# A change to a kernel

A Trainium2 kernel in raw Bass. Each change is traced through the code before it is run; then its result is given, and at the end why.

## The inputs

From the reference program:

~~~python
kernel_name = 'mk_lm_tower_d1_tok_ids512_r4_4382d6'
~~~

The reference program's inputs, by name, type and shape:

~~~text
x: int32 [2, 1024]
L0_tok_emb_weight: float32 [125, 128]
L0_tok_conv_weight: float32 [128, 1, 2]
L0_attn_w_qkv: float32 [1536, 128]
L0_attn_u_qkv: float32 [128]
L0_attn_sigma_qkv: float32 []
L0_attn_w_out: float32 [128, 512]
L0_attn_b_out: float32 [128]
L0_attn_u_out: float32 [512]
L0_attn_sigma_out: float32 []
L0_attn_temperature: float32 []
L0_ffn_controller: float32 [128, 16, 4]
L0_ffn_f1: float32 [128, 16, 4, 32]
L0_ffn_f2: float32 [16, 4, 32, 128]
~~~

## The kernel

This version passes the check below. Parts that the changes do not touch are left out, as marked.

~~~python
import numpy as np
from contextlib import ExitStack
import concourse.bass as bass
from concourse import mybir
F32 = mybir.dt.float32
F32R = mybir.dt.float32r
BF16 = mybir.dt.bfloat16
I32 = mybir.dt.int32
ALU = mybir.AluOpType
ACT = mybir.ActivationFunctionType
AXX = mybir.AxisListType.X
P = 128
B, SEQ, D = 2, 1024, 128
VOCAB = 125
H, DH = 8, 64
NT = SEQ // P
TILES = B * NT
SPH = NT
SPB = H * SPH
CPH = NT // 2
CPB = H * CPH
CW = 2 * P
HALF = SEQ // 2
GROUP = 16
ES = 64
F = 32
PAIRS = B * SEQ // (2 * GROUP)
PPT = PAIRS // TILES
NK = ES * F // P
# ... lines 30 to 35 left out
def layer_kernel(nc, tok, emb, conv, w_pairs, w_twice, wv, wqkv_rows, u_cols, wo_pairs, wo_twice, wo_rows,
                 sigma_qkv, sigma_out, temperature, b_out, controller, f1, f2, out):
    with ExitStack() as ctx:
# ... lines 39 to 42 left out
        ps = ctx.enter_context(nc.psum_tensor("ps", [P, 8, 512], F32))
        SCORES, TRANS, PV_BANK, WORK = 0, 4, 6, 7
        top, gram_ps, gu_ps, sums_ps = ps[:, 2, 0:VOCAB], ps[:, 3, 0:P], ps[:, 3, 0:1], ps[:, 3, 0:2]
        v_ps, u2_ps, out_sums_ps = ps[:, TRANS, 0:1], ps[:, PV_BANK, 0:4], ps[:, WORK, 0:2]
        ident = sb("ident", [P, P])
# ... lines 48 to 53 left out
        powers = sb("powers", [P, 3 * NT + 1])
# ... lines 55 to 68 left out
        x2 = sb("x2", [P, TILES, D])
        x2t = sb("x2t", [P, B * SEQ])
# ... lines 71 to 77 left out
        v_all = sb("v_all", [P, NT, H, P], F32R)
        v_slot = sb("v_slot", [P, 2, NT, P], F32R)
# ... lines 80 to 83 left out
        pt_hi = sb("pt_hi", [P, 2, NT, CW], F32R)
        pt_lo = sb("pt_lo", [P, 2, NT, CW], F32R)
        arena = sb("arena", [P, 8 * SEQ])
        ctrl_sb = sb("ctrl_sb", [P, ES])
        f1_sb = sb("f1_sb", [P, ES * F])
        f2_sb = sb("f2_sb", [P, NK, D])
        group_max = sb("group_max", [P, PAIRS])
        probs_flat = probs[:, :, :].rearrange("p a b -> p (a b)")
        one_hot = [probs_flat[:, 2 * SEQ * b:2 * SEQ * b + SEQ + 1] for b in range(B)]
        x2_flat = x2[:, :, :].rearrange("p t d -> p (t d)")
        tok_sb = [x2_flat[:, SEQ * b:SEQ * (b + 1)].bitcast(I32) for b in range(B)]
        hidden = [probs_flat[:, SEQ * b:SEQ * (b + 1)].rearrange("p (k g) -> p k g", g=PAIRS) for b in range(B)]
        result = probs_flat[:, 2 * SEQ:4 * SEQ].rearrange("p (t d) -> p t d", d=D)
        perm = x2t[:, :].rearrange("p (j t) -> p j t", t=2 * GROUP)
# ... lines 98 to 101 left out
        x_hat = [arena[:, 4 * SEQ:5 * SEQ].rearrange("p (t d) -> p t d", d=D), x2[:, NT:TILES, :]]
# ... lines 103 to 105 left out
        inter_p = [a.rearrange("p (t j d) -> p t j d", j=PPT, d=D)
                   for a in (arena[:, 4 * SEQ:8 * SEQ], arena[:, 0:4 * SEQ])]
        v_flat = v_all[:, :, :, :].rearrange("p t h c -> p (t h c)").bitcast(F32)
        experts_of = [v_flat[:, 4 * SEQ * b:4 * SEQ * (b + 1)] for b in range(B)]
        taken = [a.rearrange("p (e g) -> p e g", g=PAIRS) for a in experts_of]
        inter_t = [a.rearrange("p (g e) -> p g e", e=ES) for a in experts_of]
# ... lines 112 to 115 left out
        tok_loaded = [sem(f"tok_loaded{b}") for b in range(B)]
# ... lines 117 to 152 left out
        work_read = sem("work_read")
# ... lines 154 to 165 left out
        o_done = sem("o_done")
        o_moved = [sem(f"o_moved{i}") for i in range(2)]
        o_summed = sem("o_summed")
        x2_done = sem("x2_done")
        x2t_mm = sem("x2t_mm")
        x2t_done = sem("x2t_done")
        perm_zero = sem("perm_zero")
        logit_mm = sem("logit_mm")
        choose = sem("choose")
        permt_mm = sem("permt_mm")
        chosen_done = sem("chosen_done")
        taken_mm = sem("taken_mm")
        taken_left = sem("taken_left")
        taken_right = sem("taken_right")
        hid_mm = sem("hid_mm")
        hid_left = sem("hid_left")
# ... lines 182 to 185 left out
        intp_mm = sem("intp_mm")
        intp_left = sem("intp_left")
        intp_right = sem("intp_right")
        res_mm = sem("res_mm")
        result_done = sem("result_done")
        stored = sem("stored")
        N_CONST = 15
        def wait_apart(engine, semaphore, value):
            engine.wait_ge(semaphore, value)
            engine.sem_inc(wait_passed, 1)
        SUM = {(1, 2): "s0", (1, 4): "s1"}
        QK = {(0, 3): "q0", (0, 5): "q1", (0, 7): "k0", (1, 1): "k1"}
        MID = {**QK, **SUM}
        FIRST = {(0, 1): "dk0", (0, 2): "dk1", (0, 4): "dq0", (0, 5): "dq1", (0, 6): "q0", (0, 7): "q1",
                 (1, 0): "k0", (1, 1): "k1"}
        SWITCH = {(0, 0): "x0", (0, 1): "x1", (0, 2): "q0", (0, 3): "q1", (0, 5): "k0", (0, 7): "k1",
                  (1, 0): "v0", (1, 1): "v1", (1, 3): "v2", (1, 5): "v3", (1, 6): "v4", (1, 7): "v5", **SUM}
        AGAIN = {(0, 0): "v6", (0, 1): "v7", **MID}
        LAST = {**SUM, (1, 3): "t0", (1, 5): "t1", (1, 7): "l0"}
        PAIR_WORK = [FIRST, MID, MID, SWITCH, AGAIN, MID, MID, LAST, {}]
        def order(work):
            return sorted(work)
        def highs(work):
            return [x for x in order(work) if work[x][0] in "dv"]
        def splits(work):
            return [x for x in order(work) if work[x][0] in "qk"]
        USES = [sum(len(w) for w in PAIR_WORK[:i]) for i in range(9)]
        HIGHS = [sum(len(highs(w)) for w in PAIR_WORK[:i]) for i in range(9)]
        NORMS = [(0, 4), (4, 8), (8, 16), (0, 8), (8, 12), (12, 16)]
        TILES_BEFORE = [sum(b - a for a, b in NORMS[:g]) for g in range(len(NORMS))]
        LAST_OUTPUTS = [(0, 0, WORK), (1, 0, TRANS), (0, 1, TRANS + 1), (1, 1, WORK)]
# ... lines 217 to 242 stand in the diff
                "p (j d) -> p j d", d=D)
        EMBED_BANKS = (0, 1, 2, WORK)
        FIRST_HEAD = {"dk0": WORK, "dk1": TRANS, "dq0": 2, "dq1": TRANS + 1}
        FIRST_VALUES = [PV_BANK, TRANS, TRANS + 1, PV_BANK, TRANS, TRANS + 1, PV_BANK, WORK]
        class Pair:
            def __init__(self, i, p=0):
                self.work, self.b, self.i = PAIR_WORK[i], i // 4, i
                self.index = p + i
                self.step0 = 2 * SPH * p + 2 * SPH * i
                self.chunk0 = 2 * CPH * p + 2 * CPH * i
                self.head_pair = p + i % 4
                self.head = 2 * p + 2 * (i % 4)
                self.uses = len(MID) * p + USES[i]
                self.highs = HIGHS[i]
                self.slot_loads = 16 * p + 16 * i
            def use(self, k, t):
                return self.uses + order(self.work).index((k, t)) + 1
            def use_of(self, kind):
                return self.use(*next(x for x in self.work if self.work[x] == kind))
            def high(self, k, t):
                return self.highs + highs(self.work).index((k, t)) + 1
            def split(self, k, t):
                return 4 * self.index + splits(self.work).index((k, t)) + 1
        def run_pairs(engine, pair_body):
            for first in (0, 4):
                pair_body(Pair(first))
                with engine.Fori(0, 2) as p:
                    pair_body(Pair(first + 1, p))
                pair_body(Pair(first + 3))
        block = ctx.enter_context(nc.Block())
        @block.gpsimd
        def _(pool):
# ... lines 275 to 280 left out
            const(pool.memset(ident[:, :], 0.0))
# ... lines 282 to 288 left out
            const(pool.memset(powers[:, 0:2 * NT], -0.5))
            const(pool.memset(powers[:, 2 * NT:3 * NT], 0.5))
            const(pool.memset(powers[:, 3 * NT:3 * NT + 1], -1.0))
            pool.wait_ge(const_ready, count[0])
            for m, fill in ((ident, 1.0), (ident_b, 1.0), (neg_diag, NEG), (neg_block, NEG)):
# ... lines 294 to 305 left out
            pool.tensor_tensor(norm_sb[:, 26:27], norm_sb[:, 24:25], powers[:, 2 * NT:2 * NT + 1],
                               ALU.pow).then_inc(setup_pool, 1)
            pool.wait_ge(setup_dve, SETUP_OUT)
            pool.tensor_tensor(norm_sb[:, 27:28], norm_sb[:, 25:26], powers[:, 2 * NT:2 * NT + 1],
                               ALU.pow).then_inc(setup_pool, 1)
            def add_bias(b):
                pool.wait_ge(xhat_done, NT * (b + 1))
                pool.tensor_tensor(h_sb[:, b * NT:(b + 1) * NT, :], h_sb[:, b * NT:(b + 1) * NT, :],
                                   b_sb[:, :].unsqueeze(1).broadcast_to([P, NT, D]), ALU.add).then_inc(bias_added, 1)
            def clear_choices(b):
                pool.memset(perm[:, b * PAIRS // 2:(b + 1) * PAIRS // 2, :], 0.0).then_inc(perm_zero, 1)
            def split_qk(pair, k, t):
# ... lines 318 to 321 left out
                high = pair_qk[:, which, 0, c * HALF:(c + 1) * HALF]
                low = pair_qk[:, which, 1, c * HALF:(c + 1) * HALF]
                wait_apart(pool, work_read, pair.use(k, t))
# ... lines 325 to 327 left out
            def divide(pair):
                for k in range(2):
                    for t in range(SPH):
                        split_qk(pair, k, t)
                        wait_apart(pool, exp_done, pair.step0 + k * SPH + t + 1)
                        pool.tensor_tensor(inv_sum[:, t % 4:t % 4 + 1], row_sum[:, t % 4:t % 4 + 1],
                                           powers[:, 3 * NT:3 * NT + 1], ALU.pow).then_inc(recip_done, 1)
# ... lines 335 to 341 left out
                        if k == 1 and t < 2 and pair.i > 0:
# ... lines 343 to 345 left out
                            half = slice(t * HALF, (t + 1) * HALF)
                            pool.tensor_tensor(o_pair[:, 0, half], o_pair[:, 0, half], o_pair[:, 1, half],
# ... lines 348 to 358 left out
            pool.wait_ge(logit_mm, 1)
            clear_choices(1)
        @block.sync
        def _(sp):
# ... lines 363 to 370 left out
            def head_part(k, which):
                rows = slice(DH * k, DH * (k + 1))
                for part in range(2):
                    half = slice(DH * part, DH * (part + 1))
                    for dst, w, low in ((q_st, 0, part), (k_hi, 1, 0), (k_lo, 1, 1)):
                        if w == which:
                            sp.dma_start(dst[half, k, :].bitcast(F32), pair_qk[rows, w, low, :]
# ... lines 378 to 396 left out
            sp.dma_start(f2_sb[:, :, :], f2).then_inc(ffn_loaded, 16)
# ... lines 398 to 402 left out
            def pair_loads(pair):
# ... lines 404 to 406 left out
                if pair.i == 4:
                    wait_apart(sp, work_read, pair.use_of("v7"))
                    wait_apart(sp, pv_done, pair.chunk0 - CPH)
                    head_v(0, 0)
                if pair.i > 0:
                    wait_apart(sp, pv_done, pair.chunk0)
                    head_v(pair.head + 1, 1)
                    wait_apart(sp, o_done, pair.chunk0)
                    move_output(1)
                if pair.i < 7:
# ... lines 417 to 426 left out
                    wait_apart(sp, o_done, pair.chunk0 + CPH)
# ... lines 428 to 435 left out
        def _(pe):
# ... lines 437 to 463 left out
            for t in range(NT):
                pe.wait_ge(xhat_done, t + 1)
                ins = pe.transpose(ps[:, 5 + t // 4, (t % 4) * P:(t % 4 + 1) * P], x_hat[0][:, t, :], ident[:, :])
# ... lines 467 to 470 left out
            def project_qk(kind):
                which, c = "qk".index(kind[0]), int(kind[1])
                return pe.matmul(ps[:, WORK, :], w_slot[:, which, :], xt[:, c * HALF:(c + 1) * HALF],
                                 start=True, stop=True)
            def project_twice(kind, k, bank):
                which, c = "qk".index(kind[1]), int(kind[2])
                return pe.matmul(ps[:, bank, :], twice_sb[:, which, k, :], xt[:, c * HALF:(c + 1) * HALF], start=True, stop=True)
# ... lines 478 to 492 left out
            def first_values(t):
                for i in (2 * t, 2 * t + 1):
# ... lines 495 to 502 left out
                    if i == 7:
                        pe.wait_ge(work_read, 2)
                    project_values(i, FIRST_VALUES[i]).then_inc(v_mm, 1)
            def scores(pair, k, t):
                n = pair.step0 + k * SPH + t
                if pair.i == 0:
                    if k == 0 and t == 0:
                        pe.wait_ge(first_lo, 3)
                    if k == 1 and t in (0, 4):
                        pe.wait_ge(work_read, pair.use_of("dq1" if t else "dq0"))
                elif t == 0:
# ... lines 514 to 518 left out
                for c in (1 - own, own):
                    bank = ps[:, SCORES + 2 * (t % 2) + c, :]
                    q = q_st[:, k, t * P:(t + 1) * P]
                    half = slice(c * HALF, (c + 1) * HALF)
                    pe.matmul(bank, q, k_hi[:, k, half], start=True, stop=False)
                    ins = pe.matmul(bank, q, k_lo[:, k, half], start=False, stop=c != own or not by_pe)
# ... lines 525 to 529 left out
            def transposes(n, t, a, bank, begins):
# ... lines 531 to 535 left out
                for q in range(4):
                    col = (4 * a + q) * P
                    ins = pe.transpose(ps[:, bank, q * P:(q + 1) * P],
                                       probs[:, (t - T_LAG) % 4, col:col + P], ident[:, :])
                ins.then_inc(pt_ready, 1)
            def values(chunk, c_local, slot, slot_loads, quarter, begins, direct):
                if quarter == 0:
                    pe.wait_ge(lo_done, 4 * chunk + 4)
                    if not begins:
                        pe.wait_ge(o_done, chunk)
                    if begins:
                        pe.wait_ge(v_lo_done, 2 * NT)
                    if c_local == 0 and not direct:
                        pe.wait_ge(vs_loaded[slot], slot_loads)
                for jt in (2 * quarter, 2 * quarter + 1):
                    for src in (pt_hi, pt_lo):
                        ins = pe.matmul(ps[:, PV_BANK, 0:CW], v_slot[:, slot, jt, :], src[:, c_local % 2, jt, :],
                                        start=jt == 0 and src is pt_hi, stop=jt == NT - 1 and src is pt_lo)
                if quarter == 3:
                    ins.then_inc(pv_done, 1)
            def lagging(pair, k, t, drain=False):
                n = pair.step0 + k * SPH + t
                fresh = pair.i == 0 and k == 0
                tr = not (fresh and t < T_LAG) and not (drain and t >= T_LAG)
                late = t - PV_LAG - (t % 2 == 0)
                pv = not (fresh and late < 0) and not (drain and late >= 0)
# ... lines 562 to 566 left out
                for half in range(2):
                    if tr:
                        transposes(n, t, half, transposes_bank(t, half, drain),
                                   (fresh and t == T_LAG) or (drain and t > 0))
# ... lines 571 to 576 left out
                for half in range(2):
                    if pv:
                        values(chunk, c_local, slot, pair.slot_loads, half + (2 if t % 2 == 0 else 0),
                               fresh and t == PV_LAG, pair.i == 0 and (k, late) >= (0, 0))
            def expert_logits(b, bank):
                x2_pairs = x2t[:, :].rearrange("p (j u t) -> p j u t", u=2, t=GROUP)
                for u in range(2):
                    ins = pe.matmul(ps[u * ES:(u + 1) * ES, bank, :], ctrl_sb[:, :],
                                    x2_pairs[:, b * PAIRS // 2:(b + 1) * PAIRS // 2, u, :], start=True, stop=True)
                return ins
# ... lines 587 to 592 left out
            def work(pair, k, t):
# ... lines 594 to 596 left out
                if pair.i > 0 or pair.use(k, t) > 1:
                    pe.wait_ge(work_read, pair.use(k, t) - 1)
# ... lines 599 to 604 left out
                elif kind[0] == "d":
                    if kind == "dk0":
                        pe.wait_ge(setup_dve, SETUP_OUT)
                    if kind == "dq0":
                        pe.wait_ge(v_lo_done, 2 * NT)
                    ins = project_twice(kind, 1, WORK)
                elif kind[0] == "v":
                    ins = project_values(int(kind[1]), WORK)
                elif kind[0] in "xt":
                    c = int(kind[1])
                    if kind[0] == "x":
                        pe.wait_ge(xhat_done, 2 * NT)
                    else:
                        pe.wait_ge(x2_done, 4 * c + 4)
                    for j in range(4 * c, 4 * c + 4):
                        src = x_hat[1][:, j, :] if kind[0] == "x" else x2[:, j, :]
                        ins = pe.transpose(ps[:, WORK, j % 4 * P:(j % 4 + 1) * P], src, ident[:, :])
                elif kind == "l0":
                    pe.wait_ge(ffn_loaded, 48)
                    pe.wait_ge(x2t_done, 2)
                    ins = expert_logits(0, WORK)
# ... lines 626 to 630 left out
                ins.then_inc(work_mm, 1)
            def pair_steps(pair):
                for k in range(2):
                    for t in range(SPH):
                        scores(pair, k, t)
                        lagging(pair, k, t)
            run_pairs(pe, pair_steps)
            drain = Pair(8)
            def last_output(i):
                head, c, bank = LAST_OUTPUTS[i]
                pe.wait_ge(o_done, B * CPB - (1 - head) * CPH - (2 if c == 0 else 0))
                if i in (0, 3):
                    pe.wait_ge(work_read, drain.uses + i // 3)
                else:
                    pe.wait_ge(lo_done, 2 * (B * SPB - 2))
                project_output(o_slot[:, head, :], wo_last[:, head, :], c, bank).then_inc(work_mm, 1)
            for t in range(T_LAG):
                lagging(drain, 0, t, drain=True)
            last_output(0)
            last_output(1)
            for t in range(T_LAG, PV_LAG):
                lagging(drain, 0, t, drain=True)
            last_output(2)
            last_output(3)
            def choice_transposes(b):
                pe.wait_ge(choose, 4 * (b + 1))
                for t in range(NT):
                    i = NT * b + t
                    ins = pe.transpose(ps[:, CHOICE_BANKS[b][t // 4], t % 4 * P:(t % 4 + 1) * P],
                                       x2t[:, i * P:(i + 1) * P], ident[:, :])
# ... lines 661 to 692 stand in the diff
                        ins.then_inc(hid_mm, 1)
            def second_product(b, half):
                if b == 0:
                    pe.wait_ge(hid_left, half + 1)
# ... lines 697 to 708 stand in the diff
                pe.wait_ge(int_left, 2 * n + 2)
# ... lines 710 to 717 stand in the diff
                        ins = pe.transpose(ps[:, ROW_BANKS[n] + side, j * P:(j + 1) * P],
                                           inter_t[b][:, first:first + 2, :].rearrange("p u e -> p (u e)"), ident[:, :])
                    ins.then_inc(intp_mm, 1)
            def results(n):
                b, g = ROWS[n]
                pe.wait_ge(intp_left, n + 1)
                pe.wait_ge(intp_right, n + 1)
                if n >= 2:
                    pe.wait_ge(result_done, n - 1)
                for side in range(2):
                    t = 2 * g + side
                    for j in range(PPT):
                        ins = pe.matmul(ps[32 * j:32 * (j + 1), RESULT_BANK + n % 2, side * D:(side + 1) * D],
                                        perm[:, PPT * (NT * b + t) + j, :], inter_p[b][:, t, j, :],
                                        start=True, stop=True, tile_position=(0, 32 * j))
# ... lines 733 to 763 stand in the diff
        @block.scalar
        def _(act):
            act.dma_start(u_sb[:, :], u_cols).then_inc(u_loaded, 16)
            for i, x in enumerate((sigma_qkv, sigma_out, temperature)):
                act.dma_start(sig[:, i:i + 1], x.partition_broadcast(P)).then_inc(sig_loaded, 16)
            def embedded(c):
                act.wait_ge(h_mm, c + 1)
                act.activation(h_sb[:, 4 * c:4 * c + 4, :], ps[:, EMBED_BANKS[c], :].rearrange("p (t d) -> p t d", d=D),
                               ACT.Relu).then_inc(h_ready, 1)
            act.wait_ge(sig_loaded, 48)
            act.activation(norm_sb[:, 28:29], sig[:, 2:3], ACT.Exp).then_inc(setup_act, 1)
            act.wait_ge(setup_pe, 2)
            act.activation(gram_sb, gram_ps, ACT.Copy).then_inc(setup_act, 1)
            act.wait_ge(setup_pe, 3)
            act.activation(norm_sb[:, 0:1], gu_ps, ACT.Copy).then_inc(setup_act, 1)
            for c in range(4):
                embedded(c)
            act.wait_ge(setup_pe, 4)
            act.activation(norm_sb[:, 12:13], v_ps, ACT.Copy).then_inc(setup_act, 1)
            for c in range(2):
                act.wait_ge(xt_mm, c + 1)
                act.activation(xt[:, c * HALF:(c + 1) * HALF], ps[:, 5 + c, :], ACT.Copy).then_inc(xt_done, 1)
            q_scale, v_scale = norm_sb[:, 31:32], norm_sb[:, 29:30]
            def high_twice(kind, k, bank):
                half = slice(int(kind[2]) * HALF, (int(kind[2]) + 1) * HALF)
                if kind[1] == "q":
                    return act.activation(q_st[:, k, half], ps[:, bank, :], ACT.Copy, scale=q_scale)
                return act.activation(k_hi[:, k, half], ps[:, bank, :], ACT.Copy)
            def whole_qk(kind):
                which, c = "qk".index(kind[0]), int(kind[1])
                dst = pair_qk[:, which, 1, c * HALF:(c + 1) * HALF]
                if which == 0:
                    return act.activation(dst, ps[:, WORK, :], ACT.Copy, scale=q_scale)
                return act.activation(dst, ps[:, WORK, :], ACT.Copy)
            def high_values(t, bank):
                return act.activation(v_all[:, t, :, 0:DH], ps[:, bank, :].rearrange("p (h c) -> p h c", c=DH),
                                      ACT.Copy, scale=v_scale)
# ... lines 801 to 806 left out
            act.activation(norm_sb[:, 14:18], u2_ps, ACT.Copy).then_inc(setup_act, 1)
            def first_values(t):
                for i in (2 * t, 2 * t + 1):
                    act.wait_ge(v_mm, i + 1)
                    bank = ps[:, FIRST_VALUES[i], :].rearrange("p (h c) -> p h c", c=DH)
                    act.activation(v_slot[:, 0:2, i, 0:DH], bank[:, 0:2, :], ACT.Copy, scale=v_scale
                                   ).then_inc(v_hi_done, 1)
                    act.activation(v_all[:, i, 2:H, 0:DH], bank[:, 2:H, :], ACT.Copy, scale=v_scale
                                   ).then_inc(v_hi_done, 1)
            def work(pair, k, t):
# ... lines 817 to 820 left out
                if kind[0] in "qk":
                    if kind == "q0" and pair.i > 0:
                        act.wait_ge(qk_loaded[1], 6 * pair.slot_loads)
                    whole_qk(kind).then_inc(work_read, 1)
                elif kind[0] == "d":
                    high_twice(kind, 1, WORK).then_inc(work_hi, 1)
                elif kind[0] == "v":
# ... lines 828 to 830 left out
                else:
                    c = int(kind[1])
                    dst, done, before = (xt, xt_done, 2) if kind[0] == "x" else (x2t, x2t_done, 0)
                    act.activation(dst[:, c * HALF:(c + 1) * HALF], ps[:, WORK, :], ACT.Copy).then_inc(done, 1)
                    act.wait_ge(done, before + c + 1)
                    act.sem_inc(work_read, 1)
            def lagging(pair, k, t, drain=False):
                n = pair.step0 + k * SPH + t
                fresh = pair.i == 0 and k == 0
                idle = (fresh and t < T_LAG) or (drain and t >= T_LAG)
                m_local = (t - T_LAG) % SPH
                for a in range(2):
# ... lines 843 to 848 left out
                    act.activation(dst, ps[:, transposes_bank(t, a, drain), :].rearrange("p (j c) -> p j c", c=P),
                                   ACT.Copy).then_inc(hi_done, 1)
            def output(pair, k, t, drain=False):
                c_local = (t - PV_LAG - 1) // 2
                if t % 2 or (pair.i == 0 and k == 0 and c_local < 0) or (drain and c_local >= 0):
# ... lines 854 to 859 left out
                act.activation(o_slot[:, slot, cols], ps[:, PV_BANK, 0:CW], ACT.Copy).then_inc(o_done, 1)
# ... lines 861 to 876 left out
                            exponentials(pair, k, t)
                        work(pair, k, t)
                        output(pair, k, t)
                        if not first:
                            exponentials(pair, k, t)
            run_pairs(act, pair_steps)
            for t in range(PV_LAG):
                lagging(Pair(8), 0, t, drain=True)
                output(Pair(8), 0, t, drain=True)
            act.wait_ge(vs_loaded[1], 16 * 7)
            def take_copy(b, r, j):
                act.wait_ge(taken_mm, PPT * (2 * b + r) + j + 1)
                act.activation(*take_parts(b, r, j), ACT.Copy).then_inc(taken_left, 1)
            def choice_copy(b, half):
                act.wait_ge(permt_mm, 2 * b + half + 1)
                act.activation(*choice_parts(b, half), ACT.Copy).then_inc(chosen_done, 1)
            def rectify(b, half):
                act.wait_ge(hid_mm, 2 * b + half + 1)
                act.activation(*hidden_parts(b, half), ACT.Relu).then_inc(hid_left, 1)
            def inter_copies(b, half):
                act.wait_ge(int_mm, 2 * b + half + 1)
                for q in range(2):
                    act.activation(*inter_parts(b, half, q), ACT.Copy).then_inc(int_left, 1)
            def row_copy(n):
                act.wait_ge(intp_mm, 2 * n + 1)
                act.activation(*row_parts(n, 0), ACT.Copy).then_inc(intp_left, 1)
            choice_copy(0, 0)
            choice_copy(0, 1)
            for j in range(PPT):
# ... lines 906 to 931 stand in the diff
            count = [0]
            def link(ins):
                count[0] += 1
                ins.then_inc(setup_dve, 1)
                dve.wait_ge(setup_dve, count[0])
            link(dve.memset(qs[:, :], 0.0))
            link(dve.memset(table[:, :, :], 0.0))
            dve.wait_ge(emb_loaded, 16)
            link(dve.tensor_reduce(qs[0:VOCAB, 0:1], emb_sb[0:VOCAB, :], AXX, ALU.max, apply_absolute_value=True))
            dve.wait_ge(const_ready, N_CONST)
            link(dve.tensor_scalar(quant[0:VOCAB, 0:VOCAB], ident[0:VOCAB, 0:VOCAB], qs[0:VOCAB, 0:1], None, ALU.mult))
            assert count[0] == SETUP_DIAG
            def scale(i):
                link(dve.tensor_scalar(qs[0:VOCAB, 3 + i:4 + i], qs[0:VOCAB, 1 + i:2 + i], 1.0 / QMAX, None, ALU.mult))
                link(dve.reciprocal(qs[0:VOCAB, 5 + i:6 + i], qs[0:VOCAB, 3 + i:4 + i]))
            def quantise(w, q, i):
                link(dve.tensor_scalar(q, w, qs[0:VOCAB, 5 + i:6 + i], ROUND, ALU.mult, ALU.add))
                link(dve.tensor_scalar(q, q, ROUND, qs[0:VOCAB, 3 + i:4 + i], ALU.subtract, ALU.mult))
                link(dve.tensor_tensor(q, q, w, ALU.subtract))
                link(dve.tensor_tensor(q, w, q, ALU.add))
            conv_flat = conv_sb[0:VOCAB, :, :].rearrange("p k d -> p (k d)")
            dve.wait_ge(conv_loaded, 16)
            link(dve.tensor_reduce(qs[0:VOCAB, 2:3], conv_flat, AXX, ALU.max, apply_absolute_value=True))
            scale(1)
            quantise(conv_flat, quant[0:VOCAB, D:3 * D], 1)
            def rows_of(b):
                dve.wait_ge(tok_loaded[b], 16)
                dve.wait_ge(const_ready, N_CONST)
                dve.memset(one_hot[b][:, 0:1], 0.0).then_inc(one_hot_ready, 1)
# ... lines 961 to 1006 left out
            def low_twice(kind, k, bank):
                half = slice(int(kind[2]) * HALF, (int(kind[2]) + 1) * HALF)
                if kind[1] == "q":
                    low = q_st[DH:P, k, half]
                    return dve.scalar_tensor_tensor(low, ps[DH:P, bank, :], q_scale[DH:P, :], low.bitcast(F32),
                                                    ALU.mult, ALU.subtract)
                return dve.tensor_tensor(k_lo[:, k, half], ps[:, bank, :], k_hi[:, k, half].bitcast(F32), ALU.subtract)
# ... lines 1014 to 1055 left out
            def of_batch(a, b):
                return a[:, b * PAIRS // 2:(b + 1) * PAIRS // 2]
            logit = logits.rearrange("p (j t) -> p j t", t=GROUP)
            def break_ties(b, bank):
                return dve.tensor_tensor(of_batch(logit, b), ps[:, bank, :].rearrange("p (j t) -> p j t", t=GROUP),
                                         tie[:, :].unsqueeze(1).broadcast_to([P, PAIRS // 2, GROUP]), ALU.add)
            def largest(b):
                dve.tensor_reduce(of_batch(group_max, b), of_batch(logit, b), AXX, ALU.max).then_inc(choose, 1)
            def choices(b):
                dve.wait_ge(choose, 4 * b + 2)
                dve.wait_ge(perm_zero, b + 1)
                for u in range(2):
                    rows = slice(u * ES, (u + 1) * ES)
                    dve.tensor_tensor(of_batch(perm[rows, :, u * GROUP:(u + 1) * GROUP], b),
                                      of_batch(logit[rows, :, :], b),
                                      of_batch(group_max[rows, :], b).unsqueeze(2).broadcast_to(
                                          [ES, PAIRS // 2, GROUP]), ALU.is_equal).then_inc(choose, 1)
            def spread_norm(b, first, k, t):
                if k == 0 and 2 <= t < 6:
                    if t == 2 and first:
                        dve.wait_ge(h_ready, 4)
                    for i in (2 * (t - 2), 2 * (t - 2) + 1):
                        tile_statistics(b * NT + i)
                elif k == 0 and t == 6:
                    variances(2 if first else 3)
                elif k == 1 and 1 <= t < 5:
                    if t == 1:
                        dve.wait_ge(rstd_done, 3 if first else 4)
                    for i in (2 * (t - 1), 2 * (t - 1) + 1):
                        if first:
                            normalise_tile(b * NT + i, x_hat[1][:, i, :], xhat_done)
                        else:
                            normalise_tile(b * NT + i, x2[:, b * NT + i, :], x2_done)
            def add_output(first, bank):
                tiles = slice(first, first + 4)
                dve.scalar_tensor_tensor(h_sb[:, tiles, :], ps[:, bank, :].rearrange("p (t d) -> p t d", d=D),
                                         o_scale, h_sb[:, tiles, :], ALU.mult, ALU.add).then_inc(work_read, 1)
            def work(pair, k, t):
# ... lines 1094 to 1096 left out
                if kind[0] == "s":
                    dve.wait_ge(work_mm, pair.use(k, t))
                    add_output((pair.i - 1) // 4 * NT + 4 * int(kind[1]), WORK)
                    return
                if kind == "l0":
                    dve.wait_ge(qk_loaded[1], 6 * 16 * 7)
                    dve.wait_ge(work_mm, pair.use(k, t))
                    break_ties(0, WORK).then_inc(work_read, 1)
                    return
                dve.wait_ge(work_hi, pair.high(k, t))
                if kind[0] == "d":
                    low_twice(kind, 1, WORK).then_inc(work_read, 1)
                    return
                low_values(int(kind[1]), WORK).then_inc(work_read, 1)
            def lagging(pair, k, t, drain=False):
                n = pair.step0 + k * SPH + t
                fresh = pair.i == 0 and k == 0
                if (fresh and t < T_LAG) or (drain and t >= T_LAG):
                    return
                m_local = (t - T_LAG) % SPH
                for a in range(2):
# ... lines 1118 to 1120 left out
                    dve.tensor_tensor(pt_lo[at], ps[:, transposes_bank(t, a, drain), :].rearrange("p (j c) -> p j c", c=P),
# ... lines 1122 to 1136 left out
            def pair_steps(pair):
                for k in range(2):
                    for t in range(SPH):
# ... lines 1140 to 1146 left out
                                output_scale(t)
                        work(pair, k, t)
                        if (k, t) == (1, 7) and pair.i in (0, 4):
                            dve.wait_ge(bias_added, 1 + pair.i // 4)
                        if pair.i == 0:
                            spread_norm(1, True, k, t)
                        elif pair.i == 7:
                            if k == 0 and t == 0:
                                dve.wait_ge(work_read, pair.uses)
                            spread_norm(0, False, k, t)
            run_pairs(dve, pair_steps)
            drain = Pair(8)
            for t in range(T_LAG):
                lagging(drain, 0, t, drain=True)
                if t == 0:
                    dve.wait_ge(work_read, drain.uses)
                    dve.sem_inc(choose, 1)
                    largest(0)
            choices(0)
            for i, (head, c, bank) in enumerate(LAST_OUTPUTS):
                if head == 1:
                    dve.wait_ge(work_read, drain.uses + i)
                dve.wait_ge(work_mm, drain.uses + i + 1)
                add_output(NT + 4 * c, bank)
                if head == 1:
                    dve.wait_ge(work_read, drain.uses + i + 1)
                    for t in range(*NORMS[4 + c]):
                        tile_statistics(t)
                    variances(4 + c)
            for g in (4, 5):
# ... lines 1177 to 1190 stand in the diff
                    dve.tensor_copy(*inter_parts(b, half, q)).then_inc(int_right, 1)
            def row_copy(n):
                dve.wait_ge(intp_mm, 2 * n + 2)
                dve.tensor_copy(*row_parts(n, 1)).then_inc(intp_right, 1)
            def add_residual(n):
                dve.wait_ge(res_mm, n + 1)
# ... lines 1197 to 1222 stand in the diff
SETUP_DIAG = 4
SETUP_TABLES = 20
SETUP_PRODUCTS = SETUP_TABLES + 2
SETUP_RATIO = SETUP_PRODUCTS + 2
SETUP_SCALES = SETUP_RATIO + 2
SETUP_SQUARES = SETUP_SCALES + 3
SETUP_OUT = SETUP_SQUARES + 2
def kernel(**inputs):
    import concourse.bacc as bacc
    from concourse.bass_utils import run_bass_kernel_spmd
    a = {k: np.asarray(v) for k, v in inputs.items()}
    w = a["L0_attn_w_qkv"]
    wo = a["L0_attn_w_out"]
    pairs = w[:2 * H * DH].reshape(2, H // 2, P, D).transpose(1, 3, 0, 2).reshape(H // 2, D, 2 * P)
    first = w[:2 * H * DH].reshape(2, H, DH, D)[:, :2]
    wo_t = wo.reshape(D, H, DH).transpose(2, 1, 0)
    arrays = {
        "tok": a["x"].astype(np.int32, copy=False),
        "emb": np.concatenate([a["L0_tok_emb_weight"], np.zeros((P - VOCAB, D), np.float32)]),
        "conv": a["L0_tok_conv_weight"].reshape(D, 2).T,
        "w_pairs": np.concatenate([pairs, pairs[:2]], axis=0),
        "w_twice": np.stack([first, first], axis=2).transpose(4, 0, 1, 2, 3).reshape(D, 4 * P),
        "wv": w[2 * H * DH:].T,
        "wqkv_rows": w.reshape(12, P, D).transpose(1, 0, 2),
        "u_cols": np.concatenate([a["L0_attn_u_qkv"].reshape(1, D), a["L0_attn_u_out"].reshape(H // 2, P)]).T,
        "wo_pairs": wo_t.reshape(DH, H // 2, 2, D).transpose(2, 0, 1, 3).reshape(P, H // 2, D),
        "wo_twice": np.concatenate([wo_t[:, H - 2:], wo_t[:, H - 2:]], axis=0),
        "wo_rows": wo,
        "sigma_qkv": a["L0_attn_sigma_qkv"].reshape(1, 1),
# ... lines 1252 to 1254 left out
        "controller": a["L0_ffn_controller"].reshape(D, ES),
        "f1": a["L0_ffn_f1"].reshape(D, ES * F),
# ... lines 1257 to 1264 left out
    args.append(nc.dram_tensor("out_h", (B * SEQ, D), F32, kind="ExternalOutput").ap())
    layer_kernel(nc, *args)
    r = run_bass_kernel_spmd(nc, [feeds], core_ids=[0])
    return r.results[0]["out_h"].reshape(B, SEQ, D)
~~~

## The check

Each version is built for the chip and then run in the instruction-level simulator with its race detector on. The run must end, and the outputs must be finite and agree with the reference within bounds. A version can fail by a data race, a semaphore race, a deadlock, NaN or inf, wrong values, a read of memory that it has not written, or a refusal by the build. The simulator fills memory that was never written with NaN and refuses most reads of bytes that still belong to an earlier tile. The race detector takes semaphore waits and drains, with what follows from them, as order. Queue order serves between TensorE's matmuls and transposes, except in the row-tile case below; on another engine it does not order a compute instruction's write after an earlier compute instruction's read, whatever the distance. It also counts as data races, when nothing orders them, two engines on one PSUM bank and 32-partition quadrant, reads included; two matmuls from different row tiles of one tiling mode into one bank and quadrant; and two Pool instructions in which different Q7 cores both read or both write the same 16 partitions, the cores being counted from each operand's start partition. A wait on an engine's compute instruction covers its earlier compute instructions. Most reads of SBUF or PSUM bytes last written under another tensor's name are refused, padding included.

## Change 1, to the kernel above

~~~diff
--- before.py
+++ after.py
@@ -217,26 +217,27 @@
         def transposes_bank(t, a, drain):
             return 2 * (t - 1) + a if drain and t > 0 else TRANS + a
         CHOICE_BANKS = [(0, 1), (PV_BANK, WORK)]
-        TAKE_BANKS = [0, TRANS]
-        HIDDEN_BANKS = TRANS
-        INTER_BANKS = [0, TRANS]
+        TAKE_BANKS = [(0, TRANS), (TRANS, 0)]
+        ROWS_BANK, LOGIT_BANK = 0, 2
+        HIDDEN_BANKS = [TRANS, 0]
+        INTER_BANKS = [(0, TRANS), (TRANS, TRANS)]
         ROWS = [(b, g) for b in range(B) for g in range(NT // 2)]
-        ROW_BANKS = [0, 0, 0, 0, PV_BANK, 0, PV_BANK, 0]
-        RESULT_BANK = 2
+        ROW_BANKS = [2, 2, 2, PV_BANK, 2, PV_BANK, 2, PV_BANK]
+        RESULT_BANK = 0
         def choice_parts(b, half):
             return chosen[:, 4 * half:4 * half + 4, :], ps[:, CHOICE_BANKS[b][half], :].rearrange(
                 "p (t c) -> p t c", c=P)
         def take_parts(b, r, j):
             first = 2 * NT * j + 8 * r
             return (taken[b][:, :, first:first + 8],
-                    ps[:, TAKE_BANKS[b] + j, :].rearrange("p (g e) -> p e g", e=ES))
+                    ps[:, TAKE_BANKS[b][r] + j, :].rearrange("p (g e) -> p e g", e=ES))
         def hidden_parts(b, half):
-            return hidden[b][:, 8 * half:8 * half + 8, :], ps[:, HIDDEN_BANKS + half, :].rearrange(
+            return hidden[b][:, 8 * half:8 * half + 8, :], ps[:, HIDDEN_BANKS[b] + half, :].rearrange(
                 "p (k g) -> p k g", g=PAIRS)
         def inter_parts(b, half, q):
             first = NK * q + 8 * half
             return (inter_t[b][:, :, first:first + 8],
-                    ps[:, INTER_BANKS[b] + q, :].rearrange("p (k g) -> p g k", k=8))
+                    ps[:, INTER_BANKS[b][half] + q, :].rearrange("p (k g) -> p g k", k=8))
         def row_parts(n, side):
             b, g = ROWS[n]
             return inter_p[b][:, 2 * g + side, :, :], ps[:, ROW_BANKS[n] + side, :].rearrange(
@@ -661,32 +662,27 @@
                     if t % 4 == 3:
                         ins.then_inc(permt_mm, 1)
             def take_copied(b, r, j):
-                if b == 0:
-                    pe.wait_ge(taken_left, 4 * r + j + 1)
-                elif j < 2:
-                    pe.wait_ge(taken_left, 2 * PPT + 2 * r + j + 1)
+                if j < 2 or (b, r) == (0, 0):
+                    pe.wait_ge(taken_left, (4 * r if b == 0 else 6 + 2 * r) + j + 1)
                 else:
-                    pe.wait_ge(taken_right, 2 * r + j - 1)
+                    pe.wait_ge(taken_right, (0 if b == 0 else 2 + 2 * r) + j - 1)
             def take(b, r):
                 pe.wait_ge(chosen_done, 2 * b + 2)
-                if b == 1 and r == 0:
-                    pe.wait_ge(hid_left, 2)
                 for t in range(4 * r, 4 * r + 4):
                     for j in range(PPT):
-                        if t == 4 and r == 1:
-                            take_copied(b, 0, j)
                         rows = slice(32 * j, 32 * (j + 1))
-                        ins = pe.matmul(ps[:, TAKE_BANKS[b] + j, t % 4 * P:(t % 4 + 1) * P], x2[rows, NT * b + t, :],
+                        ins = pe.matmul(ps[:, TAKE_BANKS[b][r] + j, t % 4 * P:(t % 4 + 1) * P], x2[rows, NT * b + t, :],
                                         chosen[rows, t, :], start=True, stop=True, tile_position=(32 * j, 0))
                         if t % 4 == 3:
                             ins.then_inc(taken_mm, 1)
             def first_product(b):
                 for j in range(PPT):
+                    take_copied(b, 0, j)
                     take_copied(b, 1, j)
                 for k in range(NK):
                     for q in range(4):
                         e = NK * q + k
-                        ins = pe.matmul(ps[32 * q:32 * (q + 1), HIDDEN_BANKS + k // 8, k % 8 * PAIRS:(k % 8 + 1) * PAIRS],
+                        ins = pe.matmul(ps[32 * q:32 * (q + 1), HIDDEN_BANKS[b] + k // 8, k % 8 * PAIRS:(k % 8 + 1) * PAIRS],
                                         f1_sb[:, e * F:(e + 1) * F], taken[b][:, e, :], start=True, stop=True,
                                         tile_position=(0, 32 * q))
                     if k % 8 == 7:
@@ -697,12 +693,15 @@
                 else:
                     pe.wait_ge(hid_left, 3)
                     pe.wait_ge(hid_right, 1)
-                if half == 1:
-                    inter_copied(2 * b)
+                if (b, half) == (0, 1):
+                    for j in range(PPT):
+                        take_copied(1, 0, j)
+                if (b, half) == (1, 1):
+                    inter_copied(2)
                 for k in range(8 * half, 8 * half + 8):
                     for q in range(4):
                         rows = slice(F * q, F * (q + 1))
-                        ins = pe.matmul(ps[:, INTER_BANKS[b] + q, k % 8 * PAIRS:(k % 8 + 1) * PAIRS], f2_sb[rows, k, :],
+                        ins = pe.matmul(ps[:, INTER_BANKS[b][half] + q, k % 8 * PAIRS:(k % 8 + 1) * PAIRS], f2_sb[rows, k, :],
                                         hidden[b][rows, k, :], start=True, stop=True, tile_position=(F * q, 0))
                 ins.then_inc(int_mm, 1)
             def inter_copied(n):
@@ -710,8 +709,8 @@
                 pe.wait_ge(int_right, 2 * n + 2)
             def row_transposes(n):
                 b, g = ROWS[n]
-                if g == 0:
-                    inter_copied(2 * b + 1)
+                if n in (0, 3):
+                    inter_copied(1 if n == 0 else 3)
                 for side in range(2):
                     for j in range(PPT):
                         first = 2 * (NT * j + 2 * g + side)
@@ -733,31 +732,36 @@
                 ins.then_inc(res_mm, 1)
             choice_transposes(0)
             take(0, 0)
-            for t in range(NT):
-                pe.wait_ge(x2_done, NT + t + 1)
-                ins = pe.transpose(ps[:, TRANS + t // 4, (t % 4) * P:(t % 4 + 1) * P], x2[:, NT + t, :], ident[:, :])
-                if t % 4 == 3:
-                    ins.then_inc(x2t_mm, 1)
+            pe.wait_ge(work_read, drain.uses + 4)
+            pe.wait_ge(o_done, B * CPB)
             take(0, 1)
+            for c in range(2):
+                take_copied(0, 0, c)
+                for t in range(4 * c, 4 * c + 4):
+                    pe.wait_ge(x2_done, NT + t + 1)
+                    ins = pe.transpose(ps[:, ROWS_BANK + c, (t % 4) * P:(t % 4 + 1) * P], x2[:, NT + t, :], ident[:, :])
+                ins.then_inc(x2t_mm, 1)
+            take_copied(0, 0, 2)
             pe.wait_ge(x2t_done, 4)
-            expert_logits(1, PV_BANK).then_inc(logit_mm, 1)
+            expert_logits(1, LOGIT_BANK).then_inc(logit_mm, 1)
             first_product(0)
+            choice_transposes(1)
+            take_copied(0, 0, 3)
             second_product(0, 0)
-            choice_transposes(1)
+            pe.wait_ge(hid_left, 2)
             take(1, 0)
+            inter_copied(0)
+            take(1, 1)
             second_product(0, 1)
-            take(1, 1)
+            first_product(1)
             row_transposes(0)
-            first_product(1)
+            second_product(1, 0)
             results(0)
             row_transposes(1)
-            second_product(1, 0)
+            second_product(1, 1)
             results(1)
             row_transposes(2)
-            second_product(1, 1)
-            results(2)
-            row_transposes(3)
-            for n in range(3, 8):
+            for n in range(2, 8):
                 if n < 7:
                     row_transposes(n + 1)
                 results(n)
@@ -906,26 +910,24 @@
                 take_copy(0, 0, j)
             for c in range(2):
                 act.wait_ge(x2t_mm, c + 1)
-                act.activation(x2t[:, (2 + c) * HALF:(3 + c) * HALF], ps[:, TRANS + c, :], ACT.Copy
+                act.activation(x2t[:, (2 + c) * HALF:(3 + c) * HALF], ps[:, ROWS_BANK + c, :], ACT.Copy
                                ).then_inc(x2t_done, 1)
-            for j in range(PPT):
+            for j in range(2):
                 take_copy(0, 1, j)
             rectify(0, 0)
             rectify(0, 1)
+            choice_copy(1, 0)
             inter_copies(0, 0)
-            choice_copy(1, 0)
-            take_copy(1, 0, 0)
-            take_copy(1, 0, 1)
+            for r in range(2):
+                take_copy(1, r, 0)
+                take_copy(1, r, 1)
             inter_copies(0, 1)
-            take_copy(1, 1, 0)
-            take_copy(1, 1, 1)
+            rectify(1, 0)
             row_copy(0)
-            rectify(1, 0)
+            inter_copies(1, 0)
             row_copy(1)
-            inter_copies(1, 0)
-            row_copy(2)
             inter_copies(1, 1)
-            for n in range(3, 8):
+            for n in range(2, 8):
                 row_copy(n)
         @block.vector
         def _(dve):
@@ -1177,14 +1179,16 @@
                 dve.wait_ge(rstd_done, g + 1)
                 for t in range(*NORMS[g]):
                     normalise_tile(t, x2[:, t, :], x2_done)
+            def take_copy(b, r, j):
+                dve.wait_ge(taken_mm, PPT * (2 * b + r) + j + 1)
+                dve.tensor_copy(*take_parts(b, r, j)).then_inc(taken_right, 1)
+            take_copy(0, 1, 2)
+            take_copy(0, 1, 3)
             dve.wait_ge(logit_mm, 1)
-            break_ties(1, PV_BANK).then_inc(choose, 1)
+            break_ties(1, LOGIT_BANK).then_inc(choose, 1)
             dve.wait_ge(choose, 5)
             largest(1)
             choices(1)
-            def take_copy(r, j):
-                dve.wait_ge(taken_mm, PPT * (2 + r) + j + 1)
-                dve.tensor_copy(*take_parts(1, r, j)).then_inc(taken_right, 1)
             def inter_copies(b, half):
                 dve.wait_ge(int_mm, 2 * b + half + 1)
                 for q in range(2, 4):
@@ -1197,26 +1201,23 @@
                 dve.tensor_tensor(result[:, 2 * n:2 * n + 2, :],
                                   ps[:, RESULT_BANK + n % 2, 0:2 * D].rearrange("p (t d) -> p t d", d=D),
                                   h_sb[:, 2 * n:2 * n + 2, :], ALU.add).then_inc(result_done, 1)
-            inter_copies(0, 0)
             dve.wait_ge(permt_mm, 4)
             dve.tensor_copy(*choice_parts(1, 1)).then_inc(chosen_done, 1)
-            take_copy(0, 2)
-            take_copy(0, 3)
+            inter_copies(0, 0)
+            for r in range(2):
+                take_copy(1, r, 2)
+                take_copy(1, r, 3)
             inter_copies(0, 1)
-            take_copy(1, 2)
-            take_copy(1, 3)
-            row_copy(0)
             dve.wait_ge(hid_mm, 4)
             dve.tensor_scalar(*hidden_parts(1, 1), 0.0, None, ALU.max).then_inc(hid_right, 1)
+            row_copy(0)
+            inter_copies(1, 0)
             add_residual(0)
             row_copy(1)
-            inter_copies(1, 0)
+            inter_copies(1, 1)
             add_residual(1)
             row_copy(2)
-            inter_copies(1, 1)
-            add_residual(2)
-            row_copy(3)
-            for n in range(3, 8):
+            for n in range(2, 8):
                 if n < 7:
                     row_copy(n + 1)
                 add_residual(n)
~~~

### Trace

1. Hunks in order.
- Constants: takes go to banks (0-3, 4-7) for b=0 and (4-7, 0-3) for b=1. x2 transposes use banks 0,1 and logits bank 2. Hidden uses 4,5 then 0,1. Inter uses 0-3, then 4-7 three times. Row transposes use 2,3 or 6,7; results use 0,1.
- PE helpers: new `take_copied` counts, no waits inside `take`, more waits in `first_product` and `second_product`, and `row_transposes` waits at n=0 and 3.
- PE main order: two waits before `take(0, 1)`, which moves ahead of the x2 transposes; the rest is reordered.
- ACT: copies for r=1 of b=0 cut to j<2; reordered.
- DVE: takes (0,1,2) and (0,1,3) added before the logits; reordered.

2. Do the `taken_left`/`taken_right` counts match the issue order? ACT issues (0,0,0..3) = 1..4, (0,1,0..1) = 5,6, (1,0,0..1) = 7,8, (1,1,0..1) = 9,10. The formula `(4 * r if b == 0 else 6 + 2 * r) + j + 1` gives the same: 1..4, 5,6, 7,8, 9,10. DVE issues (0,1,2),(0,1,3) = 1,2, then 3,4, then 5,6. `(0 if b == 0 else 2 + 2 * r) + j - 1` gives 1,2; 3,4; 5,6. Each semaphore has one incrementing engine. `taken_mm` runs 4 per take in PE order (0,0),(0,1),(1,0),(1,1), which agrees with `PPT * (2 * b + r) + j + 1`: DVE's first waits are 7 and 8.

3. Are banks 4-7 free for `take(0, 1)`? `work_read >= drain.uses + 4` covers all four last outputs in 7, 4, 5, 7. `o_done >= B * CPB` = 64 covers bank 6. Banks 4,5 also held the drain's transposes at t=0; `last_output(1)` already waited `lo_done` before overwriting bank 4, and `last_output(2)` writes 5 after it. DVE increments `work_read` in its LAST_OUTPUTS loop, needing only `work_mm`, so the wait is reachable.

4. The DVE now writes `taken[0]`, which overlays `v_all`. Could a head_v DMA still be reading it? ACT waits `vs_loaded[1]` for 16*7 before `choice_copy(0, 0)`; PE waits `chosen_done` 2 in the take, and DVE waits `taken_mm` 7. That chain orders slot 1's loads. Slot 0's loads are awaited by PE in `values`, which precedes the takes. The columns are 16j+8r: 40..47 and 56..63 on DVE, 8..15 and 24..31 on ACT for r=1; disjoint. The operands are a PSUM read and an SBUF write of fp32, legal on VectorE.

5. x2 transposes to banks 0,1: `take_copied(0, 0, c)` waits `taken_left` c+1, so bank c has been read. `x2t_mm` rises once per c, matching ACT's `c + 1`; `x2t_done` then goes to 3 and 4. Logits to bank 2 follow `take_copied(0, 0, 2)` and `x2t_done` 4. ACT's read of bank 3 may overlap with the logits, but on a different bank. DVE's two takes precede its logit wait, and `take(0, 1)` precedes the transposes on PE, so no circle forms.

6. `first_product(0)` waits every take of b=0 and writes banks 4,5, whose readers were ACT takes 5,6. `choice_transposes(1)` writes 6,7, read by DVE takes 1,2, already awaited. It waits `choose` 8: batch 0 ends at 4, break_ties gives 5, largest 6, choices 7 and 8. Pool's clear waits `logit_mm`, already raised.
Does overwriting `chosen` collide with takes of b=0? ACT's and DVE's copies wait `permt_mm` 3 and 4, raised after `take(0, 1)` on PE, whose matmuls complete in program order as the Trainium skill's TensorE page states. Closed.

7. `second_product(0, 0)` to banks 0-3: 0,1 by `x2t_done` 4; 2 by `choose` 8, which includes break_ties; 3 by `take_copied(0, 0, 3)`, i.e. `taken_left` 4. Row tile q writes bank q only, so no two row tiles share a bank.
`take(1, 0)` to 4-7: `hid_left` 2 covers the two rectifies of 4,5; `chosen_done` 4 covers the choice copies of 6,7. Only four increments exist, so both engines' must have arrived.

8. `take(1, 1)` to 0-3 after `inter_copied(0)`: `int_left` and `int_right` at 2 each. ACT and DVE reach `inter_copies(0, 0)` needing `int_mm` 1, `permt_mm` and, for ACT's rectifies, `hid_mm`, all earlier on PE. `second_product(0, 1)` to 4-7 waits `taken_left` 8 and `taken_right` 4 through `take_copied(1, 0, j)`; row tile q again meets bank 4+q. `hid_left` 2 covers its hidden half.
Inter writes over `taken[0]` follow `int_mm` 1, after `first_product(0)` has read it.

9. `first_product(1)` waits all of b=1's takes; banks 0,1 were ACT takes 9,10. ACT and DVE issue the (1,1) takes before `inter_copies(0, 1)`, and PE issues `take(1, 1)` before `second_product(0, 1)`, so both engines advance. `row_transposes(0)` uses 2,3, read by DVE takes 5,6 (awaited one product earlier), and waits `inter_copied(1)` = 4,4, so all 64 experts' columns of `inter_t[0]` are present.
`second_product(1, 0)` to 4-7: the same `inter_copied(1)` frees them. It waits `hid_left` 3 and `hid_right` 1, so hidden banks 0 and 1 are read before results.

10. Results: bank 0 at n=0 and bank 1 at n=1 are free by step 9. At n=2, `result_done` 1 frees bank 0. `row_transposes(1)` reuses 2,3 with no wait of its own: `results(0)` just waited `intp_left` 1 and `intp_right` 1. `second_product(1, 1)` waits `inter_copied(2)` = 6,6, supplied by `inter_copies(1, 0)`, which both engines place before row_copy(1).
Row 2 on bank 2 follows `results(1)`. Row 3 on 6,7 waits `inter_copied(3)` = 8,8, also enough for `inter_t[1]` at n=4. Middle trip n=4: row 5 reuses 6,7 after `results(3)` waited row 3's copies. Last: row 7 at n=6 follows `results(5)`. The alternation holds.

11. Could the tail deadlock? PE order: first(1), row0, sp(1,0), res0, row1, sp(1,1), res1, row2, row3, res2. ACT: rectify, copy0, inter(1,0), copy1, inter(1,1), copy2. DVE: hidden, copy0, inter(1,0), add0, copy1, inter(1,1), add1, copy2, copy3, add2. Each wait points to an earlier PE item, and each PE wait to an earlier item on ACT or DVE. ACT copies side 0 (bank 2 or 6) and DVE side 1 (3 or 7), so the two never share a bank.

12. Uncertain remainder: the arena layout lines are left out; `inter_p` is still written after `choose` 8, so after the logits are consumed. Riskiest new access is `second_product(0, 0)` on bank 2 after the logits, closed by `pe.wait_ge(choose, 4 * (b + 1))` in the preceding `choice_transposes(1)`. No fault found; the forecast is a pass.

Verdict before the run: it passes the check (chance of passing: 91 in 100).

### Result

The version passed the check. It also gave the right result on a Trainium2 chip.

## Why change 1 passed

A near version failed with a data race:

~~~text
PsumBankConflict: PSUM bank conflict (core 0): Activation READ(ps) and the earlier PE WRITE(ps) both use PSUM bank 2, partitions 0-31, and nothing orders them: the earlier instruction is PE instruction #3172 and engine Activation is only synchronized with PE instructions through #3164.
Prior Instruction I-4846 :  PE Matmult out=[dt.float32@ps_set+1408:[[4096, 128], [1, 128]]] in=[dt.float32@ident_set:[[128, 128], [1, 128]], dt.float32@v_all_set+3840:[[8192, 128], [1, 128]]] start_tensor_calc=True stop_tensor_calc=True is_transpose=True tile_size=(128, 128) tile_position=(0, 0)  update:S[intp_mm]++1
[cut]
~~~

From that version to this one:

~~~diff
--- before.py
+++ after.py
@@ -223,5 +223,5 @@
         INTER_BANKS = [(0, TRANS), (TRANS, TRANS)]
         ROWS = [(b, g) for b in range(B) for g in range(NT // 2)]
-        ROW_BANKS = [2, 2, 2, 2, PV_BANK, 2, PV_BANK, 2]
+        ROW_BANKS = [2, 2, 2, PV_BANK, 2, PV_BANK, 2, PV_BANK]
         RESULT_BANK = 0
         def choice_parts(b, half):
@@ -710,6 +710,6 @@
             def row_transposes(n):
                 b, g = ROWS[n]
-                if g == 0:
-                    inter_copied(2 * b + 1)
+                if n in (0, 3):
+                    inter_copied(1 if n == 0 else 3)
                 for side in range(2):
                     for j in range(PPT):
~~~

The easiest place to break is the row pipeline at the tail. The lengthened loop `for n in range(2, 8):` issues `row_transposes(n + 1)` before `results(n)`, so row 3 is transposed before `results(2)` waits `intp_left` 3 and `intp_right` 3, that is, before row 2's copies are known to be done. In the kernel before the change, `results(2)` came before `row_transposes(3)`, and this allowed `ROW_BANKS` to begin `[0, 0, 0, 0, ...`.

The near version kept four equal leading banks, `[2, 2, 2, 2, ...`. Its message fits: `ps_set+1408` is bank 2, column 384, and `v_all_set+3840` is pair 60, so the write is row 3, side 0, j=3. PE #3172 is eight transposes after #3164, the last of row 2's side 0, which the ACT copy of row 2 waited for. The reader is therefore very likely `row_copy(2)`.

Here `ROW_BANKS = [2, 2, 2, PV_BANK, 2, PV_BANK, 2, PV_BANK]` puts row 3 in banks 6 and 7. `inter_copied(1 if n == 0 else 3)`, moved to n=3, waits for 8 and 8, so the copies of `second_product(1, 1)` have left those banks first. The rule comes from the PSUM page and the message: two engines on one bank and quadrant need a semaphore between them.

The trace in hindsight. Two side remarks are false but harmless. Step 1 says there are no waits inside `take`, but `pe.wait_ge(chosen_done, 2 * b + 2)` stays there, and step 7 uses it. Step 5 lets ACT's read of bank 3 overlap with the logits, but ACT raises `x2t_done` to 4 only after `take_copy(0, 0, 3)`, and PE waits for that 4 before the logits. Step 10 decided it: row 3 on banks 6,7, `inter_copied(3)` = 8,8, and the alternation to row 7 recount correctly. Step 11 lists row 3 before `results(2)`, but no step says that this is why the bank must differ, and step 12 named bank 2 under `second_product(0, 0)` as riskiest instead. Step 3's drain banks depend on `T_LAG`, and step 12's arena layout on left-out lines; the pass settles both doubts for the simulator, and the chip run gave the right result.

To carry over. When a software-pipelined loop starts one trip earlier, so that a producer moves ahead of the consumer whose waits freed its PSUM bank, check that consecutive trips use different banks and that the new bank's last reader is awaited before that trip.
